# Rework of the transpose shares per quad, of the last block's route for quads 8 and 9, and of the closing normalisation from pairs to single quads

A Trainium2 kernel in raw Bass, reviewed for correctness before it was run.

## The reference

~~~python
import numpy as np
import jax
import jax.numpy as jnp
def _softmax(x, axis=-1):
    return jax.nn.softmax(x, axis=axis)
def _gelu(x):
    return jax.nn.gelu(x, approximate=True)
def _silu(x):
    return jax.nn.silu(x)
def _sigmoid(x):
    return jax.nn.sigmoid(x)
def _layernorm(x, axis=-1, eps=1e-05):
    m = jnp.mean(x, axis=axis, keepdims=True)
    v = jnp.var(x, axis=axis, keepdims=True)
    return (x - m) / jnp.sqrt(v + eps)
def _scatter_add(tgt, idx, src, axis=0):
    return tgt.at[idx].add(src)
def _segment_sum(src, seg, n):
    return jax.ops.segment_sum(src, seg, n)
kernel_name = 'mk_adj_resnorm_d1_adj_r2_208f80'
def setup_inputs(seed: int=0):
    np.random.seed(seed)
    _w = jnp.asarray
    def _rec_inputs():
        import jax
        import jax.numpy as jnp
        _gk = jax.random.key(seed)
        x = 0.0001732 + 1 * jax.random.normal(jax.random.fold_in(_gk, 1), (5120, 64), jnp.float32)
        _a = jax.random.bernoulli(jax.random.fold_in(_gk, 2), 0.00078125, (5120, 5120))
        _af = _a.astype(jnp.float32)
        _af = _af * jax.random.uniform(jax.random.fold_in(_gk, 3), (5120, 5120), jnp.float32, 0.05, 0.02)
        adj = _af
        return (x, adj)
    x, adj = _rec_inputs()
    def _L0_gnn_setup():
        import jax, jax.numpy as jnp
        import numpy as np
        N_USERS = 2048
        N_ITEMS = 3072
        EMB = 64
        LN_EPS = 1e-05
        key = jax.random.key(seed)
        ks = jax.random.split(key, 10)
        N = N_USERS + N_ITEMS
        ego = jax.random.normal(ks[0], (N, EMB), jnp.float32)
        adj = (jax.random.uniform(ks[1], (N, N), jnp.float32) < 0.01).astype(jnp.float32) * 0.02
        xav = float(np.sqrt(6.0 / (EMB + EMB)))
        W_u = jax.random.uniform(ks[2], (EMB, EMB), jnp.float32, -xav, xav)
        W_i = jax.random.uniform(ks[3], (EMB, EMB), jnp.float32, -xav, xav)
        diag_u = jax.random.uniform(ks[4], (N_USERS,), jnp.float32, 0.99, 1.01)
        diag_i = jax.random.uniform(ks[5], (N_ITEMS,), jnp.float32, 0.99, 1.01)
        par_u = jax.random.uniform(ks[6], (2,), jnp.float32, 0.0, 0.99)
        par_i = jax.random.uniform(ks[7], (2,), jnp.float32, 0.0, 0.99)
        ln_gamma = jnp.ones((EMB,), jnp.float32)
        ln_beta = jnp.zeros((EMB,), jnp.float32)
        return {'ego_embeddings': ego, 'adj': adj, 'W_u': W_u, 'diag_u': diag_u, 'par_u': par_u, 'W_i': W_i, 'diag_i': diag_i, 'par_i': par_i, 'ln_gamma': ln_gamma, 'ln_beta': ln_beta}
    _L0_gnn_all = _L0_gnn_setup()
    _L0_gnn_in = {k: v for k, v in _L0_gnn_all.items() if k in ('W_u', 'diag_u', 'par_u', 'W_i', 'diag_i', 'par_i', 'ln_gamma', 'ln_beta')}
    del _L0_gnn_all
    return {'x': x, 'adj': adj, 'L0_gnn_W_u': _L0_gnn_in['W_u'], 'L0_gnn_diag_u': _L0_gnn_in['diag_u'], 'L0_gnn_par_u': _L0_gnn_in['par_u'], 'L0_gnn_W_i': _L0_gnn_in['W_i'], 'L0_gnn_diag_i': _L0_gnn_in['diag_i'], 'L0_gnn_par_i': _L0_gnn_in['par_i'], 'L0_gnn_ln_gamma': _L0_gnn_in['ln_gamma'], 'L0_gnn_ln_beta': _L0_gnn_in['ln_beta']}
def reference(x, adj, L0_gnn_W_u, L0_gnn_diag_u, L0_gnn_par_u, L0_gnn_W_i, L0_gnn_diag_i, L0_gnn_par_i, L0_gnn_ln_gamma, L0_gnn_ln_beta):
    import jax
    import jax.numpy as jnp
    def _L0_gnn_ref(ego_embeddings, adj, W_u, diag_u, par_u, W_i, diag_i, par_i, ln_gamma, ln_beta):
        import jax, jax.numpy as jnp
        import numpy as np
        N_USERS = 2048
        N_ITEMS = 3072
        EMB = 64
        LN_EPS = 1e-05
        nu = diag_u.shape[0]
        res = ego_embeddings
        ego_u = ego_embeddings[:nu]
        ego_i = ego_embeddings[nu:]
        u = par_u[0] * par_u[1] * (diag_u[:, None] * ego_u @ W_u) + ego_u
        i = par_i[0] * par_i[1] * (diag_i[:, None] * ego_i @ W_i) + ego_i
        e = jnp.concatenate([u, i], axis=0)
        h = adj @ (adj.T @ e)
        mu = jnp.mean(h, axis=-1, keepdims=True)
        var = jnp.var(h, axis=-1, keepdims=True)
        out = (h - mu) * jax.lax.rsqrt(var + LN_EPS) * ln_gamma + ln_beta + res
        return out
    x = _layernorm(x + _L0_gnn_ref(x, adj, L0_gnn_W_u, L0_gnn_diag_u, L0_gnn_par_u, L0_gnn_W_i, L0_gnn_diag_i, L0_gnn_par_i, L0_gnn_ln_gamma, L0_gnn_ln_beta), axis=-1)
    return x
_drawn_inputs = setup_inputs
def setup_inputs(seed=0):
    import zlib
    import numpy as np
    out = dict(_drawn_inputs(seed))
    spreads = {'L0_gnn_ln_gamma': (1.0, 0.2), 'L0_gnn_ln_beta': (0.0, 0.1)}
    factors = {'L0_gnn_diag_u': 8.0, 'L0_gnn_W_i': 6.328, 'L0_gnn_diag_i': 8.0}
    for name, (base, spread) in spreads.items():
        noise = np.random.default_rng([zlib.crc32(name.encode()), seed]).standard_normal(out[name].shape)
        drawn = base * np.exp(spread * noise) if base else spread * noise
        out[name] = jnp.asarray(drawn.astype(out[name].dtype))
    for name, factor in factors.items():
        out[name] = (out[name] * factor).astype(out[name].dtype)
    return out
~~~

## The kernel before

This version passed the check below.

~~~python
from contextlib import ExitStack
import concourse.bass as bass
from concourse import mybir
F32 = mybir.dt.float32
BF16 = mybir.dt.bfloat16
ALU = mybir.AluOpType
ACT = mybir.ActivationFunctionType
AX_X = mybir.AxisListType.X
P = 128
S = 32
R = P // S
V = 4
QUAD = P * V
BLOCK = 512
M = BLOCK // P
EPS = 1e-5
PARTS = [(a, (a + d) % R) for d in range(R) for a in range(R)]
SHARES = ((8, 8, 0), (6, 6, 4))
T_AFTER = (4, 5)
def build(nc, x, adj, W_u, diag_u, par_u, W_i, diag_i, par_i, gamma, beta, out):
    N, D = x.shape
    NU = diag_u.shape[0]
    QUADS = N // QUAD
    PAIRS = QUADS // 2
    LAST = PAIRS - 1
    VQ = 2 * LAST
    BLOCKS = N // BLOCK
    UQ = NU // QUAD
    UP = UQ // 2
    G = 2 * V
    assert N % (2 * QUAD) == 0 and N % BLOCK == 0 and NU % (2 * QUAD) == 0 and 2 * D == P
    x_rows = x.rearrange("(q p v) f -> p q v f", p=P, v=V)
    out_rows = out.rearrange("(q p v) f -> p q v f", p=P, v=V)
    adj_rows = adj.rearrange("(q p v) c -> q p v c", p=P, v=V)
    with ExitStack() as ctx:
        def sb(name, shape, dt=F32):
            return ctx.enter_context(nc.sbuf_tensor(name, shape, dt))
        def sem(name):
            return ctx.enter_context(nc.semaphore(name))
        raw = sb("raw", [P, QUADS, V, BLOCK])
        adjT = sb("adjT", [P, QUADS, R, QUAD])
        squares = sb("squares", [P, 2, R, QUAD])
        x_sb = sb("x_sb", [P, QUADS, V, D])
        e_sb = sb("e_sb", [P, QUADS, V, D])
        tT_sb = sb("tT_sb", [P, BLOCK])
        t_sb = sb("t_sb", [P, M, D])
        ident = sb("ident", [P, P])
        centre = sb("centre", [P, 2, D])
        w2 = sb("w2", [P, 2, P])
        zeros = sb("zeros", [P, 512], BF16)
        scale = sb("scale", [P, QUADS, V])
        par = sb("par", [P, 2, 2])
        par01 = sb("par01", [P, 2])
        gb = sb("gb", [P, 2, D])
        eps = sb("eps", [P, 1])
        stat = sb("stat", [P, PAIRS, 7, G])
        xT = adjT[:, 2 * LAST:QUADS, :, :].rearrange("p q i n -> p (q i) n")[:, 0:PAIRS, :]
        yT = e_sb[:, :, :, :].rearrange("p (b q) v f -> p b (q v f)", q=2)
        hT = raw[:, 0:2, :, :].rearrange("p q v c -> p (q v) c")[:, 0:PAIRS, :]
        h_ps = ctx.enter_context(nc.psum_tensor("h_ps", [P, PAIRS, 512], F32))
        t_ps = ctx.enter_context(nc.psum_tensor("t_ps", [P, BLOCK], F32))
        tr_ps = ctx.enter_context(nc.psum_tensor("tr_ps", [P, 2, 512], F32))
        raw_loaded = [sem(f"raw_loaded{q}") for q in range(QUADS)]
        x_loaded = sem("x_loaded")
        w_loaded = sem("w_loaded")
        scale_loaded = sem("scale_loaded")
        gb_loaded = sem("gb_loaded")
        w2_zeroed = sem("w2_zeroed")
        ident_zeroed = sem("ident_zeroed")
        ident_ready = sem("ident_ready")
        centre_set = sem("centre_set")
        centre_ready = sem("centre_ready")
        constants_ready = sem("constants_ready")
        xT_done = sem("xT_done")
        xT_copied = sem("xT_copied")
        yT_done = sem("yT_done")
        yT_copied = sem("yT_copied")
        y_done = sem("y_done")
        y_scaled = sem("y_scaled")
        par_ready = sem("par_ready")
        scale_ready = sem("scale_ready")
        e_ready = sem("e_ready")
        x2_ready = sem("x2_ready")
        quad_gathered = sem("quad_gathered")
        pair_spread = sem("pair_spread")
        quad_squared = sem("quad_squared")
        vector_moved = sem("vector_moved")
        scalar_moved = sem("scalar_moved")
        rest_moved = [sem(f"rest_moved{k}") for k in range(2)]
        REST = 16 * SHARES[1][2]
        tile_turned = sem("tile_turned")
        tile_stored = sem("tile_stored")
        gather_done = sem("gather_done")
        gather_copied = sem("gather_copied")
        t_turned = sem("t_turned")
        t_ready = sem("t_ready")
        hT_copied = sem("hT_copied")
        h_centred = sem("h_centred")
        squared1 = sem("squared1")
        summed1 = sem("summed1")
        rooted1 = sem("rooted1")
        inverted1 = sem("inverted1")
        scaled1 = sem("scaled1")
        times_gamma = sem("times_gamma")
        affine_done = sem("affine_done")
        summed2 = sem("summed2")
        centred2 = sem("centred2")
        squared2 = sem("squared2")
        varied2 = sem("varied2")
        rooted2 = sem("rooted2")
        inverted2 = sem("inverted2")
        out_ready = sem("out_ready")
        out_stored = sem("out_stored")
        block = ctx.enter_context(nc.Block())
        def wait(eng, s, n):
            if not isinstance(n, int) or n > 0:
                eng.wait_ge(s, n)
        def couple(b, c):
            return 2 * b + c // 2, 2 * (c % 2)
        def first(j):
            return isinstance(j, int) and j == 0
        def later_quads(j):
            return range(T_AFTER[0 if first(j) else 1] + 1, VQ)
        def shares(j):
            v, a, d = SHARES[0 if first(j) else 1]
            return PARTS[:v], PARTS[v:v + a], PARTS[v + a:]
        def part(q, k, i, to):
            return squares[S * i:S * i + S, k, to, :], adjT[S * to:S * to + S, q, i, :]
        @block.sync
        def _(sp):
            def load(j, q):
                if q < VQ:
                    if isinstance(j, int) and j == 1:
                        sp.wait_ge(quad_gathered, q + 1)
                    wait(sp, quad_squared, (j - 1) * VQ + q + 1)
                else:
                    wait(sp, tile_turned, (j - 1) * G + V * (q - VQ + 1))
                sp.dma_start(raw[:, q, :, :], adj_rows[q, :, :, bass.ds(j * BLOCK, BLOCK)])\
                    .then_inc(raw_loaded[q], 16)
            def move(j, q):
                for i, to in shares(j)[2]:
                    src, dst = part(q, q % 2, i, to)
                    sp.dma_start(dst, src).then_inc(rest_moved[q % 2], 16)
            sp.dma_start(x_sb[:, :, :, :], x_rows).then_inc(x_loaded, 16)
            sp.wait_ge(w2_zeroed, 1)
            for k, w in enumerate((W_u, W_i)):
                for a in range(2):
                    sp.dma_start(w2[D * a:D * a + D, k, D * a:D * a + D], w).then_inc(w_loaded, 16)
            for q in range(QUADS):
                load(0, q)
            def whole_block(j):
                for q in range(QUADS):
                    load(j + 1, q)
                    if q < VQ and not first(j):
                        move(j, q)
            whole_block(0)
            with sp.Fori(1, BLOCKS - 1) as j:
                whole_block(j)
            for q in range(VQ):
                sp.wait_ge(quad_squared, (BLOCKS - 1) * VQ + q + 1)
                move(BLOCKS - 1, q)
            for b in range(PAIRS):
                sp.wait_ge(out_ready, b + 1)
                sp.dma_start(out_rows[:, 2 * b:2 * b + 2, :, :], e_sb[:, 2 * b:2 * b + 2, :, :])\
                    .then_inc(out_stored, 16)
            sp.wait_ge(out_stored, 16 * PAIRS)
        @block.gpsimd
        def _(pool):
            nc.gpsimd.memset(ident[:, :], 0.0).then_inc(ident_zeroed, 1)
            nc.gpsimd.memset(w2[:, :, :], 0.0).then_inc(w2_zeroed, 1)
            pool.wait_ge(ident_zeroed, 1)
            nc.gpsimd.affine_select(out=ident[:, :], in_=ident[:, :], compare_op=ALU.not_equal, fill=1.0,
                                    base=0, pattern=[[-1, P]], channel_multiplier=1).then_inc(ident_ready, 1)
            for b in range(PAIRS):
                pool.wait_ge(y_scaled, b + 1)
                s = e_sb[:, 2 * b:2 * b + 2, :, :]
                nc.gpsimd.tensor_tensor(s, s, x_sb[:, 2 * b:2 * b + 2, :, :], ALU.add).then_inc(e_ready, 1)
            for k, g in enumerate((gamma, beta)):
                pool.dma_start(gb[:, k, :], g.partition_broadcast(P)).then_inc(gb_loaded, 16)
            pool.wait_ge(e_ready, PAIRS)
            x2 = x_sb[:, :, :, :].rearrange("p q v f -> p (q v) f")
            nc.gpsimd.tensor_tensor(x2, x2, x2, ALU.add).then_inc(x2_ready, 1)
            pool.wait_ge(gb_loaded, 16 * 2)
            pool.wait_ge(x2_ready, 1)
            nc.gpsimd.tensor_tensor(x2, x2, gb[:, 1:2, :].to_broadcast([P, QUADS * V, D]), ALU.add)\
                .then_inc(x2_ready, 1)
            nc.gpsimd.memset(centre[:, :, :], 0.0).then_inc(centre_set, 1)
            pool.wait_ge(centre_set, 1)
            for a in range(2):
                nc.gpsimd.memset(centre[D * a:D * a + D, a, :], -1.0 / D).then_inc(centre_set, 1)
            pool.wait_ge(centre_set, 3)
            cc = centre[:, :, :].rearrange("p a f -> p (a f)")
            nc.gpsimd.tensor_tensor(cc, cc, ident[:, :], ALU.add).then_inc(centre_ready, 1)
            for b in range(PAIRS):
                pool.wait_ge(scaled1, b + 1)
                if b == 0:
                    pool.wait_ge(x2_ready, 2)
                z = e_sb[:, 2 * b:2 * b + 2, :, :].rearrange("p q v f -> p (q v) f")
                nc.gpsimd.tensor_tensor(z, z, gb[:, 0:1, :].to_broadcast([P, G, D]), ALU.mult).then_inc(times_gamma, 1)
                pool.wait_ge(times_gamma, b + 1)
                nc.gpsimd.tensor_tensor(z, z, x2[:, G * b:G * b + G, :], ALU.add).then_inc(affine_done, 1)
        @block.scalar
        def _(act):
            for k, p in enumerate((par_u, par_i)):
                act.dma_start(par[:, k, :], p.partition_broadcast(P)).then_inc(scale_loaded, 16)
            for a, b, d in ((0, UQ, diag_u), (UQ, QUADS, diag_i)):
                act.dma_start(scale[:, a:b, :], d.rearrange("(q p v) -> p q v", p=P, v=V)).then_inc(scale_loaded, 16)
            for b in range(PAIRS):
                act.wait_ge(xT_done, b + 1)
                nc.scalar.copy(xT[:, b, :], h_ps[:, b, :]).then_inc(xT_copied, 1)
            for b in range(PAIRS):
                act.wait_ge(yT_done, b + 1)
                nc.scalar.copy(yT[:, b, :], h_ps[:, b, :]).then_inc(yT_copied, 1)
            def move(j, q):
                act.wait_ge(quad_squared, j * VQ + q + 1)
                last = None
                for i, to in shares(j)[1]:
                    src, dst = part(q, q % 2, i, to)
                    before, last = last, nc.scalar.copy(dst, src)
                last.then_inc(scalar_moved, 1)
                if first(j):
                    before.then_inc(rest_moved[q % 2], REST)
            def store(j, u):
                act.wait_ge(tile_turned, j * G + u + 1)
                nc.scalar.copy(adjT[:, VQ + u // V, :, P * (u % V):P * (u % V) + P],
                               tr_ps[:, u % 2, :].rearrange("p (m r) -> p m r", r=P)).then_inc(tile_stored, 1)
            for q in range(VQ):
                if q not in later_quads(0):
                    move(0, q)
            for u in range(G):
                store(0, u)
            for q in later_quads(0):
                move(0, q)
            for q in range(VQ):
                if q not in later_quads(1):
                    move(1, q)
            with act.Fori(2, BLOCKS) as j:
                for u in range(G):
                    store(j - 1, u)
                for q in later_quads(1):
                    move(j - 1, q)
                for q in range(VQ):
                    if q not in later_quads(1):
                        move(j, q)
            for u in range(G):
                store(BLOCKS - 1, u)
            for q in later_quads(BLOCKS - 1):
                move(BLOCKS - 1, q)
            act.wait_ge(constants_ready, 2)
            def rows(b):
                return e_sb[:, 2 * b:2 * b + 2, :, :].rearrange("p q v f -> p (q v f)")
            def root(b, of, to):
                return nc.scalar.activation(stat[:, b, to, :], stat[:, b, of, :], ACT.Sqrt,
                                            bias=eps[:, :], scale=1.0 / D)
            for n in range(PAIRS + 2):
                if n < PAIRS:
                    act.wait_ge(pair_spread, PAIRS * (BLOCKS - 1) + n + 1)
                    nc.scalar.copy(hT[:, n, :], h_ps[:, n, :]).then_inc(hT_copied, 1)
                    act.wait_ge(h_centred, n + 1)
                    nc.scalar.activation(rows(n), h_ps[:, n, :], ACT.Square).then_inc(squared1, 1)
                    act.wait_ge(summed1, n + 1)
                    root(n, 0, 1).then_inc(rooted1, 1)
                if 0 <= n - 1 < PAIRS:
                    act.wait_ge(centred2, n)
                    nc.scalar.activation(h_ps[:, n - 1, :], rows(n - 1), ACT.Square).then_inc(squared2, 1)
                if 0 <= n - 2:
                    act.wait_ge(varied2, n - 1)
                    root(n - 2, 4, 5).then_inc(rooted2, 1)
        @block.vector
        def _(dve):
            nc.vector.memset(zeros[:, :], 0.0).then_inc(constants_ready, 1)
            nc.vector.memset(eps[:, :], EPS).then_inc(constants_ready, 1)
            def square(j, q):
                k = q % 2
                dve.wait_ge(raw_loaded[q], 16 * (j + 1))
                if k == 0 and not first(j):
                    dve.wait_ge(pair_spread, (j - 1) * PAIRS + q // 2 + 1)
                n = j * VQ + q - 1
                wait(dve, vector_moved, n)
                wait(dve, scalar_moved, n)
                wait(dve, rest_moved[k], REST * (j * (VQ // 2) + q // 2))
                nc.vector.transpose(squares[:, k, :, :].rearrange("p t (a r) -> p a t r", r=S),
                                    raw[:, q, :, :].rearrange("p v (m t c) -> p (v m) t c", t=R, c=S))\
                    .then_inc(quad_squared, 1)
            def move(j, q):
                dve.wait_ge(quad_squared, j * VQ + q + 1)
                for i, to in shares(j)[0]:
                    src, dst = part(q, q % 2, i, to)
                    last = nc.vector.tensor_copy(dst, src)
                last.then_inc(vector_moved, 1)
            def finish_t(j):
                dve.wait_ge(gather_done, j + 1)
                nc.vector.tensor_copy(tT_sb[:, :], t_ps[:, :]).then_inc(gather_copied, 1)
                for half in range(2):
                    dve.wait_ge(t_turned, 2 * j + half + 1)
                    nc.vector.tensor_reduce(
                        t_sb[:, 2 * half:2 * half + 2, :],
                        tr_ps[:, half, 0:2 * P].rearrange("p (m s f) -> p m f s", m=2, s=2),
                        AX_X, ALU.add).then_inc(t_ready, 1)
            EARLY = range(1)
            for q in EARLY:
                square(0, q)
                move(0, q)
            dve.wait_ge(scale_loaded, 16 * 4)
            nc.vector.tensor_tensor(par01[:, :], par[:, :, 0], par[:, :, 1], ALU.mult).then_inc(par_ready, 1)
            dve.wait_ge(par_ready, 1)
            for k, (a, b) in enumerate(((0, UQ), (UQ, QUADS))):
                nc.vector.tensor_scalar(scale[:, a:b, :], scale[:, a:b, :], par01[:, k:k + 1], None,
                                        ALU.mult).then_inc(scale_ready, 1)
            dve.wait_ge(scale_ready, 2)
            for b in range(PAIRS):
                dve.wait_ge(y_done, b + 1)
                s = scale[:, 2 * b:2 * b + 2, :].rearrange("p q v -> p (q v)").unsqueeze(2).to_broadcast([P, G, D])
                nc.vector.tensor_tensor(e_sb[:, 2 * b:2 * b + 2, :, :].rearrange("p q v f -> p (q v) f"),
                                        h_ps[:, b, :].rearrange("p (g f) -> p g f", f=D), s,
                                        ALU.mult).then_inc(y_scaled, 1)
            def whole_block(j):
                for q in range(VQ):
                    if not (first(j) and q in EARLY):
                        square(j, q)
                        move(j, q)
                    if q + 1 == later_quads(j)[0]:
                        finish_t(j)
            whole_block(0)
            with dve.Fori(1, BLOCKS) as j:
                whole_block(j)
            def over_row(b, k):
                return stat[:, b, k, :].unsqueeze(2).to_broadcast([P, G, D])
            def bank(b):
                return h_ps[:, b, :].rearrange("p (g f) -> p g f", f=D)
            def rows(b):
                return e_sb[:, 2 * b:2 * b + 2, :, :].rearrange("p q v f -> p (q v) f")
            def first_norm(b):
                dve.wait_ge(squared1, b + 1)
                nc.vector.tensor_reduce(stat[:, b, 0, :], rows(b), AX_X, ALU.add).then_inc(summed1, 1)
                dve.wait_ge(rooted1, b + 1)
                nc.vector.reciprocal(stat[:, b, 2, :], stat[:, b, 1, :]).then_inc(inverted1, 1)
                dve.wait_ge(inverted1, b + 1)
                nc.vector.tensor_tensor(rows(b), bank(b), over_row(b, 2), ALU.mult).then_inc(scaled1, 1)
            def second_mean(b):
                dve.wait_ge(affine_done, b + 1)
                nc.vector.tensor_reduce(stat[:, b, 3, :], rows(b), AX_X, ALU.add).then_inc(summed2, 1)
                dve.wait_ge(summed2, b + 1)
                nc.vector.scalar_tensor_tensor(rows(b), over_row(b, 3), -1.0 / D, rows(b), ALU.mult, ALU.add)\
                    .then_inc(centred2, 1)
            def second_norm(b):
                dve.wait_ge(squared2, b + 1)
                nc.vector.tensor_reduce(stat[:, b, 4, :], bank(b), AX_X, ALU.add).then_inc(varied2, 1)
                dve.wait_ge(rooted2, b + 1)
                nc.vector.reciprocal(stat[:, b, 6, :], stat[:, b, 5, :]).then_inc(inverted2, 1)
                dve.wait_ge(inverted2, b + 1)
                nc.vector.tensor_tensor(rows(b), rows(b), over_row(b, 6), ALU.mult).then_inc(out_ready, 1)
            for n in range(PAIRS + 2):
                if n < PAIRS:
                    first_norm(n)
                if 0 <= n - 1 < PAIRS:
                    second_mean(n - 1)
                if 0 <= n - 2:
                    second_norm(n - 2)
        @block.tensor
        def _(pe):
            pe.wait_ge(ident_ready, 1)
            pe.wait_ge(x_loaded, 16)
            for b in range(PAIRS):
                for c in range(4):
                    q, v = couple(b, c)
                    last = nc.tensor.transpose(h_ps[:, b, P * c:P * c + P],
                                               x_sb[:, q, v:v + 2, :].rearrange("p v f -> p (v f)"), ident[:, :])
                last.then_inc(xT_done, 1)
            pe.wait_ge(w_loaded, 16 * 4)
            for b in range(PAIRS):
                pe.wait_ge(xT_copied, b + 1)
                nc.tensor.matmul(h_ps[:, b, :], w2[:, 0 if b < UP else 1, :], xT[:, b, :],
                                 start=True, stop=True).then_inc(yT_done, 1)
            for b in range(PAIRS):
                pe.wait_ge(yT_copied, b + 1)
                for c in range(4):
                    last = nc.tensor.transpose(h_ps[:, b, P * c:P * c + P], yT[:, b, P * c:P * c + P], ident[:, :])
                last.then_inc(y_done, 1)
            def gather(j, b, c):
                q, v = couple(b, c)
                if c % 2 == 0:
                    pe.wait_ge(raw_loaded[q], 16 * (j + 1))
                for k in range(2):
                    last = nc.tensor.matmul(t_ps[D * k:D * k + D, :], e_sb[:, q, v + k, :], raw[:, q, v + k, :],
                                            start=(b == 0 and c == 0), stop=(b == LAST and c == 3))
                if b == LAST and c == 3:
                    last.then_inc(gather_done, 1)
                elif c % 2 == 1 and b < LAST and isinstance(j, int):
                    last.then_inc(quad_gathered, 1)
            def turn_tile(j, u):
                if u >= 2:
                    pe.wait_ge(tile_stored, j * G + u - 1)
                for m in range(M):
                    last = nc.tensor.transpose(tr_ps[:, u % 2, P * m:P * m + P],
                                               raw[:, VQ + u // V, u % V, P * m:P * m + P], ident[:, :])
                last.then_inc(tile_turned, 1)
            def turn_t(j, half):
                if half == 0:
                    pe.wait_ge(gather_copied, j + 1)
                pe.wait_ge(tile_stored, j * G + half + 1)
                for m in range(2):
                    last = nc.tensor.transpose(tr_ps[:, half, P * m:P * m + P],
                                               tT_sb[:, P * (2 * half + m):P * (2 * half + m + 1)], ident[:, :])
                last.then_inc(t_turned, 1)
            def spread(j, b, m):
                if m == 0 and b < LAST:
                    pe.wait_ge(vector_moved, j * VQ + 2 * b + 2)
                    pe.wait_ge(scalar_moved, j * VQ + 2 * b + 2)
                    for k in range(2):
                        pe.wait_ge(rest_moved[k], REST * (j * (VQ // 2) + b + 1))
                if m == 0 and b == LAST:
                    pe.wait_ge(tile_stored, (j + 1) * G)
                for k in range(2):
                    if b < LAST:
                        cols = adjT[:, 2 * b + k, :, :].rearrange("p i (v m r) -> p m v i r", v=V, m=M)[:, m, :, :, :]
                    else:
                        cols = adjT[:, 2 * b + k, m, :]
                    last = nc.tensor.matmul(h_ps[D * k:D * k + D, b, :], t_sb[:, m, :], cols,
                                            start=False, stop=(m == M - 1), skip_group_check=True)
                if m == M - 1:
                    last.then_inc(pair_spread, 1)
            def turn_over(j, more):
                def gather_more(c):
                    if more:
                        gather(j + 1, 0, c)
                turn_tile(j, 0)
                turn_tile(j, 1)
                turn_t(j, 0)
                turn_t(j, 1)
                gather_more(0)
                for half in range(2):
                    pe.wait_ge(t_ready, 2 * j + half + 1)
                    turn_tile(j, 2 + half)
                gather_more(1)
                turn_tile(j, 4)
                spread(j, 0, 0)
                turn_tile(j, 5)
                gather_more(2)
                spread(j, 0, 1)
                turn_tile(j, 6)
                gather_more(3)
                spread(j, 0, 2)
                turn_tile(j, 7)
                spread(j, 0, 3)
            for b in range(PAIRS):
                pe.wait_ge(e_ready, b + 1)
                for c in range(4):
                    gather(0, b, c)
            pe.wait_ge(constants_ready, 2)
            for b in range(PAIRS):
                nc.tensor.matmul(h_ps[:, b, :], zeros[:, 0:P], zeros[:, :], start=True, stop=True)
            with pe.Fori(1, BLOCKS) as j:
                turn_over(j - 1, True)
                for b in range(1, PAIRS):
                    for c in range(4):
                        gather(j, b, c)
                        spread(j - 1, b, c)
            def centre_h(b):
                if b == 0:
                    pe.wait_ge(centre_ready, 1)
                pe.wait_ge(hT_copied, b + 1)
                rows = h_ps[:, b, :].rearrange("p (s v f) -> p v s f", s=2, v=V)
                for v in range(V):
                    last = nc.tensor.matmul(rows[:, v, :, :], hT[:, b, P * v:P * v + P], centre[:, :, :],
                                            start=True, stop=True)
                last.then_inc(h_centred, 1)
            turn_over(BLOCKS - 1, False)
            for b in range(1, PAIRS):
                for m in range(M):
                    spread(BLOCKS - 1, b, m)
                centre_h(b - 1)
            centre_h(LAST)
_NAMES = ["x", "adj", "L0_gnn_W_u", "L0_gnn_diag_u", "L0_gnn_par_u", "L0_gnn_W_i", "L0_gnn_diag_i",
          "L0_gnn_par_i", "L0_gnn_ln_gamma", "L0_gnn_ln_beta"]
def kernel(**inputs):
    import numpy as np
    import concourse.bacc as bacc
    from concourse.bass_utils import run_bass_kernel_spmd
    nc = bacc.Bacc("TRN2", target_bir_lowering=False, num_devices=1)
    arrays, args = {}, []
    for name in _NAMES:
        a = np.ascontiguousarray(inputs[name])
        arrays[f"in_{name}"] = a
        args.append(nc.dram_tensor(f"in_{name}", a.shape, mybir.dt.from_np(a.dtype), kind="ExternalInput").ap())
    out = nc.dram_tensor("out_0", inputs["x"].shape, F32, kind="ExternalOutput").ap()
    build(nc, *args, out)
    r = run_bass_kernel_spmd(nc, [arrays], core_ids=[0])
    return r.results[0]["out_0"]
~~~

## The change

The change balances the engines better at both ends of the kernel. In block 0, quads from `LOADED` on also give four of their sixteen part moves to the DMA queue, and ScalarE interleaves its part copies with its tile stores. In the last block quads 8 and 9 take the VectorE transpose route instead of TensorE, so both routes now store `adjT` in one layout. The two closing layer norms run quad by quad instead of pair by pair, so that ScalarE, VectorE, GpSimd and the output DMAs overlap at a finer grain.

~~~diff
--- before.py
+++ after.py
@@ -15,8 +15,9 @@
 M = BLOCK // P
 EPS = 1e-5
 PARTS = [(a, (a + d) % R) for d in range(R) for a in range(R)]
 SHARES = ((8, 8, 0), (6, 6, 4))
+LOADED = 5
 T_AFTER = (4, 5)
 def build(nc, x, adj, W_u, diag_u, par_u, W_i, diag_i, par_i, gamma, beta, out):
     N, D = x.shape
     NU = diag_u.shape[0]
@@ -52,9 +53,9 @@
         par = sb("par", [P, 2, 2])
         par01 = sb("par01", [P, 2])
         gb = sb("gb", [P, 2, D])
         eps = sb("eps", [P, 1])
-        stat = sb("stat", [P, PAIRS, 7, G])
+        stat = sb("stat", [P, QUADS, 7, V])
         xT = adjT[:, 2 * LAST:QUADS, :, :].rearrange("p q i n -> p (q i) n")[:, 0:PAIRS, :]
         yT = e_sb[:, :, :, :].rearrange("p (b q) v f -> p b (q v f)", q=2)
         hT = raw[:, 0:2, :, :].rearrange("p q v c -> p (q v) c")[:, 0:PAIRS, :]
         h_ps = ctx.enter_context(nc.psum_tensor("h_ps", [P, PAIRS, 512], F32))
@@ -118,12 +119,18 @@
         def couple(b, c):
             return 2 * b + c // 2, 2 * (c % 2)
         def first(j):
             return isinstance(j, int) and j == 0
+        def last_block(j):
+            return isinstance(j, int) and j == BLOCKS - 1
+        def early_quads(j):
+            return range(T_AFTER[0 if first(j) else 1] + 1)
         def later_quads(j):
-            return range(T_AFTER[0 if first(j) else 1] + 1, VQ)
-        def shares(j):
-            v, a, d = SHARES[0 if first(j) else 1]
+            return range(T_AFTER[0 if first(j) else 1] + 1, QUADS if last_block(j) else VQ)
+        def early_shares(j, q):
+            return first(j) and q < LOADED
+        def shares(j, q):
+            v, a, d = SHARES[0 if early_shares(j, q) else 1]
             return PARTS[:v], PARTS[v:v + a], PARTS[v + a:]
         def part(q, k, i, to):
             return squares[S * i:S * i + S, k, to, :], adjT[S * to:S * to + S, q, i, :]
         @block.sync
@@ -137,9 +144,9 @@
                     wait(sp, tile_turned, (j - 1) * G + V * (q - VQ + 1))
                 sp.dma_start(raw[:, q, :, :], adj_rows[q, :, :, bass.ds(j * BLOCK, BLOCK)])\
                     .then_inc(raw_loaded[q], 16)
             def move(j, q):
-                for i, to in shares(j)[2]:
+                for i, to in shares(j, q)[2]:
                     src, dst = part(q, q % 2, i, to)
                     sp.dma_start(dst, src).then_inc(rest_moved[q % 2], 16)
             sp.dma_start(x_sb[:, :, :, :], x_rows).then_inc(x_loaded, 16)
             sp.wait_ge(w2_zeroed, 1)
@@ -150,21 +157,20 @@
                 load(0, q)
             def whole_block(j):
                 for q in range(QUADS):
                     load(j + 1, q)
-                    if q < VQ and not first(j):
+                    if q < VQ:
                         move(j, q)
             whole_block(0)
             with sp.Fori(1, BLOCKS - 1) as j:
                 whole_block(j)
-            for q in range(VQ):
+            for q in range(QUADS):
                 sp.wait_ge(quad_squared, (BLOCKS - 1) * VQ + q + 1)
                 move(BLOCKS - 1, q)
-            for b in range(PAIRS):
-                sp.wait_ge(out_ready, b + 1)
-                sp.dma_start(out_rows[:, 2 * b:2 * b + 2, :, :], e_sb[:, 2 * b:2 * b + 2, :, :])\
-                    .then_inc(out_stored, 16)
-            sp.wait_ge(out_stored, 16 * PAIRS)
+            for q in range(QUADS):
+                sp.wait_ge(out_ready, q + 1)
+                sp.dma_start(out_rows[:, q, :, :], e_sb[:, q, :, :]).then_inc(out_stored, 16)
+            sp.wait_ge(out_stored, 16 * QUADS)
         @block.gpsimd
         def _(pool):
             nc.gpsimd.memset(ident[:, :], 0.0).then_inc(ident_zeroed, 1)
             nc.gpsimd.memset(w2[:, :, :], 0.0).then_inc(w2_zeroed, 1)
@@ -190,16 +196,16 @@
                 nc.gpsimd.memset(centre[D * a:D * a + D, a, :], -1.0 / D).then_inc(centre_set, 1)
             pool.wait_ge(centre_set, 3)
             cc = centre[:, :, :].rearrange("p a f -> p (a f)")
             nc.gpsimd.tensor_tensor(cc, cc, ident[:, :], ALU.add).then_inc(centre_ready, 1)
-            for b in range(PAIRS):
-                pool.wait_ge(scaled1, b + 1)
-                if b == 0:
-                    pool.wait_ge(x2_ready, 2)
-                z = e_sb[:, 2 * b:2 * b + 2, :, :].rearrange("p q v f -> p (q v) f")
-                nc.gpsimd.tensor_tensor(z, z, gb[:, 0:1, :].to_broadcast([P, G, D]), ALU.mult).then_inc(times_gamma, 1)
-                pool.wait_ge(times_gamma, b + 1)
-                nc.gpsimd.tensor_tensor(z, z, x2[:, G * b:G * b + G, :], ALU.add).then_inc(affine_done, 1)
+            pool.wait_ge(x2_ready, 2)
+            for q in range(QUADS):
+                pool.wait_ge(scaled1, q + 1)
+                z = e_sb[:, q, :, :]
+                nc.gpsimd.tensor_tensor(z, z, gb[:, 0:1, :].to_broadcast([P, V, D]), ALU.mult).then_inc(times_gamma, 1)
+                pool.wait_ge(times_gamma, q + 1)
+                nc.gpsimd.tensor_tensor(z, z, x_sb[:, q, :, :], ALU.add).then_inc(affine_done, 1)
+        HELD = 3
         @block.scalar
         def _(act):
             for k, p in enumerate((par_u, par_i)):
                 act.dma_start(par[:, k, :], p.partition_broadcast(P)).then_inc(scale_loaded, 16)
@@ -210,60 +216,68 @@
                 nc.scalar.copy(xT[:, b, :], h_ps[:, b, :]).then_inc(xT_copied, 1)
             for b in range(PAIRS):
                 act.wait_ge(yT_done, b + 1)
                 nc.scalar.copy(yT[:, b, :], h_ps[:, b, :]).then_inc(yT_copied, 1)
-            def move(j, q):
-                act.wait_ge(quad_squared, j * VQ + q + 1)
-                last = None
-                for i, to in shares(j)[1]:
-                    src, dst = part(q, q % 2, i, to)
-                    before, last = last, nc.scalar.copy(dst, src)
-                last.then_inc(scalar_moved, 1)
-                if first(j):
-                    before.then_inc(rest_moved[q % 2], REST)
+            def move(j, q, a=0, b=R * R):
+                mine = shares(j, q)[1]
+                for n in range(a, min(b, len(mine))):
+                    if n == 0:
+                        act.wait_ge(quad_squared, j * VQ + q + 1)
+                    src, dst = part(q, q % 2, *mine[n])
+                    copied = nc.scalar.copy(dst, src)
+                    if n == len(mine) - 2 and early_shares(j, q):
+                        copied.then_inc(rest_moved[q % 2], REST)
+                    if n == len(mine) - 1:
+                        copied.then_inc(scalar_moved, 1)
             def store(j, u):
                 act.wait_ge(tile_turned, j * G + u + 1)
-                nc.scalar.copy(adjT[:, VQ + u // V, :, P * (u % V):P * (u % V) + P],
-                               tr_ps[:, u % 2, :].rearrange("p (m r) -> p m r", r=P)).then_inc(tile_stored, 1)
-            for q in range(VQ):
-                if q not in later_quads(0):
-                    move(0, q)
-            for u in range(G):
-                store(0, u)
-            for q in later_quads(0):
-                move(0, q)
-            for q in range(VQ):
-                if q not in later_quads(1):
-                    move(1, q)
+                nc.scalar.copy(adjT[:, VQ + u // V, :, (u % V) * P:(u % V) * P + P].rearrange("p i (m r) -> p m i r", m=M),
+                               tr_ps[:, u % 2, :].rearrange("p (m i r) -> p m i r", m=M, i=R)).then_inc(tile_stored, 1)
+            def early(j):
+                for q in early_quads(j)[:-1]:
+                    move(j, q)
+                move(j, early_quads(j)[-1], 0, HELD)
+            def over(j):
+                store(j, 0)
+                store(j, 1)
+                move(j, early_quads(j)[-1], HELD)
+                store(j, 2)
+                store(j, 3)
+                for u in range(V, G):
+                    move(j, later_quads(j)[0], 2 * (u - V), 2 * (u - V) + 2)
+                    store(j, u)
+                move(j, later_quads(j)[0], 2 * V)
+                for q in later_quads(j)[1:]:
+                    move(j, q)
+            early(0)
+            over(0)
+            early(1)
             with act.Fori(2, BLOCKS) as j:
-                for u in range(G):
-                    store(j - 1, u)
-                for q in later_quads(1):
-                    move(j - 1, q)
-                for q in range(VQ):
-                    if q not in later_quads(1):
-                        move(j, q)
-            for u in range(G):
-                store(BLOCKS - 1, u)
+                over(j - 1)
+                early(j)
+            move(BLOCKS - 1, early_quads(BLOCKS - 1)[-1], HELD)
             for q in later_quads(BLOCKS - 1):
                 move(BLOCKS - 1, q)
             act.wait_ge(constants_ready, 2)
-            def rows(b):
-                return e_sb[:, 2 * b:2 * b + 2, :, :].rearrange("p q v f -> p (q v f)")
-            def root(b, of, to):
-                return nc.scalar.activation(stat[:, b, to, :], stat[:, b, of, :], ACT.Sqrt,
+            def rows(q):
+                return e_sb[:, q, :, :].rearrange("p v f -> p (v f)")
+            def bank(q):
+                return h_ps[:, q // 2, 256 * (q % 2):256 * (q % 2) + 256]
+            def root(q, of, to):
+                return nc.scalar.activation(stat[:, q, to, :], stat[:, q, of, :], ACT.Sqrt,
                                             bias=eps[:, :], scale=1.0 / D)
-            for n in range(PAIRS + 2):
-                if n < PAIRS:
-                    act.wait_ge(pair_spread, PAIRS * (BLOCKS - 1) + n + 1)
-                    nc.scalar.copy(hT[:, n, :], h_ps[:, n, :]).then_inc(hT_copied, 1)
-                    act.wait_ge(h_centred, n + 1)
-                    nc.scalar.activation(rows(n), h_ps[:, n, :], ACT.Square).then_inc(squared1, 1)
+            for n in range(QUADS + 2):
+                if n < QUADS:
+                    if n % 2 == 0:
+                        act.wait_ge(pair_spread, PAIRS * (BLOCKS - 1) + n // 2 + 1)
+                        nc.scalar.copy(hT[:, n // 2, :], h_ps[:, n // 2, :]).then_inc(hT_copied, 1)
+                        act.wait_ge(h_centred, n // 2 + 1)
+                    nc.scalar.activation(rows(n), bank(n), ACT.Square).then_inc(squared1, 1)
                     act.wait_ge(summed1, n + 1)
                     root(n, 0, 1).then_inc(rooted1, 1)
-                if 0 <= n - 1 < PAIRS:
+                if 0 <= n - 1 < QUADS:
                     act.wait_ge(centred2, n)
-                    nc.scalar.activation(h_ps[:, n - 1, :], rows(n - 1), ACT.Square).then_inc(squared2, 1)
+                    nc.scalar.activation(bank(n - 1), rows(n - 1), ACT.Square).then_inc(squared2, 1)
                 if 0 <= n - 2:
                     act.wait_ge(varied2, n - 1)
                     root(n - 2, 4, 5).then_inc(rooted2, 1)
         @block.vector
@@ -283,9 +297,9 @@
                                     raw[:, q, :, :].rearrange("p v (m t c) -> p (v m) t c", t=R, c=S))\
                     .then_inc(quad_squared, 1)
             def move(j, q):
                 dve.wait_ge(quad_squared, j * VQ + q + 1)
-                for i, to in shares(j)[0]:
+                for i, to in shares(j, q)[0]:
                     src, dst = part(q, q % 2, i, to)
                     last = nc.vector.tensor_copy(dst, src)
                 last.then_inc(vector_moved, 1)
             def finish_t(j):
@@ -296,10 +310,10 @@
                     nc.vector.tensor_reduce(
                         t_sb[:, 2 * half:2 * half + 2, :],
                         tr_ps[:, half, 0:2 * P].rearrange("p (m s f) -> p m f s", m=2, s=2),
                         AX_X, ALU.add).then_inc(t_ready, 1)
-            EARLY = range(1)
-            for q in EARLY:
+            LANDED = range(1)
+            for q in LANDED:
                 square(0, q)
                 move(0, q)
             dve.wait_ge(scale_loaded, 16 * 4)
             nc.vector.tensor_tensor(par01[:, :], par[:, :, 0], par[:, :, 1], ALU.mult).then_inc(par_ready, 1)
@@ -314,47 +328,51 @@
                 nc.vector.tensor_tensor(e_sb[:, 2 * b:2 * b + 2, :, :].rearrange("p q v f -> p (q v) f"),
                                         h_ps[:, b, :].rearrange("p (g f) -> p g f", f=D), s,
                                         ALU.mult).then_inc(y_scaled, 1)
             def whole_block(j):
-                for q in range(VQ):
-                    if not (first(j) and q in EARLY):
+                for q in early_quads(j):
+                    if not (first(j) and q in LANDED):
                         square(j, q)
                         move(j, q)
-                    if q + 1 == later_quads(j)[0]:
-                        finish_t(j)
+                finish_t(j)
+                for q in later_quads(j):
+                    square(j, q)
+                    move(j, q)
             whole_block(0)
-            with dve.Fori(1, BLOCKS) as j:
+            with dve.Fori(1, BLOCKS - 1) as j:
                 whole_block(j)
-            def over_row(b, k):
-                return stat[:, b, k, :].unsqueeze(2).to_broadcast([P, G, D])
-            def bank(b):
-                return h_ps[:, b, :].rearrange("p (g f) -> p g f", f=D)
-            def rows(b):
-                return e_sb[:, 2 * b:2 * b + 2, :, :].rearrange("p q v f -> p (q v) f")
-            def first_norm(b):
-                dve.wait_ge(squared1, b + 1)
-                nc.vector.tensor_reduce(stat[:, b, 0, :], rows(b), AX_X, ALU.add).then_inc(summed1, 1)
-                dve.wait_ge(rooted1, b + 1)
-                nc.vector.reciprocal(stat[:, b, 2, :], stat[:, b, 1, :]).then_inc(inverted1, 1)
-                dve.wait_ge(inverted1, b + 1)
-                nc.vector.tensor_tensor(rows(b), bank(b), over_row(b, 2), ALU.mult).then_inc(scaled1, 1)
-            def second_mean(b):
-                dve.wait_ge(affine_done, b + 1)
-                nc.vector.tensor_reduce(stat[:, b, 3, :], rows(b), AX_X, ALU.add).then_inc(summed2, 1)
-                dve.wait_ge(summed2, b + 1)
-                nc.vector.scalar_tensor_tensor(rows(b), over_row(b, 3), -1.0 / D, rows(b), ALU.mult, ALU.add)\
+            whole_block(BLOCKS - 1)
+            def over_row(q, k):
+                return stat[:, q, k, :].unsqueeze(2).to_broadcast([P, V, D])
+            def bank(q):
+                return h_ps[:, q // 2, 256 * (q % 2):256 * (q % 2) + 256].rearrange("p (v f) -> p v f", f=D)
+            def first_norm(q):
+                rows = e_sb[:, q, :, :]
+                dve.wait_ge(squared1, q + 1)
+                nc.vector.tensor_reduce(stat[:, q, 0, :], rows, AX_X, ALU.add).then_inc(summed1, 1)
+                dve.wait_ge(rooted1, q + 1)
+                nc.vector.reciprocal(stat[:, q, 2, :], stat[:, q, 1, :]).then_inc(inverted1, 1)
+                dve.wait_ge(inverted1, q + 1)
+                nc.vector.tensor_tensor(rows, bank(q), over_row(q, 2), ALU.mult).then_inc(scaled1, 1)
+            def second_mean(q):
+                rows = e_sb[:, q, :, :]
+                dve.wait_ge(affine_done, q + 1)
+                nc.vector.tensor_reduce(stat[:, q, 3, :], rows, AX_X, ALU.add).then_inc(summed2, 1)
+                dve.wait_ge(summed2, q + 1)
+                nc.vector.scalar_tensor_tensor(rows, over_row(q, 3), -1.0 / D, rows, ALU.mult, ALU.add)\
                     .then_inc(centred2, 1)
-            def second_norm(b):
-                dve.wait_ge(squared2, b + 1)
-                nc.vector.tensor_reduce(stat[:, b, 4, :], bank(b), AX_X, ALU.add).then_inc(varied2, 1)
-                dve.wait_ge(rooted2, b + 1)
-                nc.vector.reciprocal(stat[:, b, 6, :], stat[:, b, 5, :]).then_inc(inverted2, 1)
-                dve.wait_ge(inverted2, b + 1)
-                nc.vector.tensor_tensor(rows(b), rows(b), over_row(b, 6), ALU.mult).then_inc(out_ready, 1)
-            for n in range(PAIRS + 2):
-                if n < PAIRS:
+            def second_norm(q):
+                rows = e_sb[:, q, :, :]
+                dve.wait_ge(squared2, q + 1)
+                nc.vector.tensor_reduce(stat[:, q, 4, :], bank(q), AX_X, ALU.add).then_inc(varied2, 1)
+                dve.wait_ge(rooted2, q + 1)
+                nc.vector.reciprocal(stat[:, q, 6, :], stat[:, q, 5, :]).then_inc(inverted2, 1)
+                dve.wait_ge(inverted2, q + 1)
+                nc.vector.tensor_tensor(rows, rows, over_row(q, 6), ALU.mult).then_inc(out_ready, 1)
+            for n in range(QUADS + 2):
+                if n < QUADS:
                     first_norm(n)
-                if 0 <= n - 1 < PAIRS:
+                if 0 <= n - 1 < QUADS:
                     second_mean(n - 1)
                 if 0 <= n - 2:
                     second_norm(n - 2)
         @block.tensor
@@ -397,50 +415,45 @@
                 last.then_inc(tile_turned, 1)
             def turn_t(j, half):
                 if half == 0:
                     pe.wait_ge(gather_copied, j + 1)
-                pe.wait_ge(tile_stored, j * G + half + 1)
+                if not last_block(j):
+                    pe.wait_ge(tile_stored, j * G + half + 1)
                 for m in range(2):
                     last = nc.tensor.transpose(tr_ps[:, half, P * m:P * m + P],
                                                tT_sb[:, P * (2 * half + m):P * (2 * half + m + 1)], ident[:, :])
                 last.then_inc(t_turned, 1)
             def spread(j, b, m):
-                if m == 0 and b < LAST:
+                if m == 0 and (b < LAST or last_block(j)):
                     pe.wait_ge(vector_moved, j * VQ + 2 * b + 2)
                     pe.wait_ge(scalar_moved, j * VQ + 2 * b + 2)
                     for k in range(2):
                         pe.wait_ge(rest_moved[k], REST * (j * (VQ // 2) + b + 1))
-                if m == 0 and b == LAST:
+                elif m == 0:
                     pe.wait_ge(tile_stored, (j + 1) * G)
                 for k in range(2):
-                    if b < LAST:
-                        cols = adjT[:, 2 * b + k, :, :].rearrange("p i (v m r) -> p m v i r", v=V, m=M)[:, m, :, :, :]
-                    else:
-                        cols = adjT[:, 2 * b + k, m, :]
+                    cols = adjT[:, 2 * b + k, :, :].rearrange("p i (v m r) -> p m v i r", v=V, m=M)[:, m, :, :, :]
                     last = nc.tensor.matmul(h_ps[D * k:D * k + D, b, :], t_sb[:, m, :], cols,
                                             start=False, stop=(m == M - 1), skip_group_check=True)
                 if m == M - 1:
                     last.then_inc(pair_spread, 1)
-            def turn_over(j, more):
-                def gather_more(c):
-                    if more:
-                        gather(j + 1, 0, c)
+            def turn_over(j):
                 turn_tile(j, 0)
                 turn_tile(j, 1)
                 turn_t(j, 0)
                 turn_t(j, 1)
-                gather_more(0)
+                gather(j + 1, 0, 0)
                 for half in range(2):
                     pe.wait_ge(t_ready, 2 * j + half + 1)
                     turn_tile(j, 2 + half)
-                gather_more(1)
+                gather(j + 1, 0, 1)
                 turn_tile(j, 4)
                 spread(j, 0, 0)
                 turn_tile(j, 5)
-                gather_more(2)
+                gather(j + 1, 0, 2)
                 spread(j, 0, 1)
                 turn_tile(j, 6)
-                gather_more(3)
+                gather(j + 1, 0, 3)
                 spread(j, 0, 2)
                 turn_tile(j, 7)
                 spread(j, 0, 3)
             for b in range(PAIRS):
@@ -450,9 +463,9 @@
             pe.wait_ge(constants_ready, 2)
             for b in range(PAIRS):
                 nc.tensor.matmul(h_ps[:, b, :], zeros[:, 0:P], zeros[:, :], start=True, stop=True)
             with pe.Fori(1, BLOCKS) as j:
-                turn_over(j - 1, True)
+                turn_over(j - 1)
                 for b in range(1, PAIRS):
                     for c in range(4):
                         gather(j, b, c)
                         spread(j - 1, b, c)
@@ -464,13 +477,16 @@
                 for v in range(V):
                     last = nc.tensor.matmul(rows[:, v, :, :], hT[:, b, P * v:P * v + P], centre[:, :, :],
                                             start=True, stop=True)
                 last.then_inc(h_centred, 1)
-            turn_over(BLOCKS - 1, False)
-            for b in range(1, PAIRS):
+            turn_t(BLOCKS - 1, 0)
+            turn_t(BLOCKS - 1, 1)
+            pe.wait_ge(t_ready, 2 * BLOCKS)
+            for b in range(PAIRS):
                 for m in range(M):
                     spread(BLOCKS - 1, b, m)
-                centre_h(b - 1)
+                if b > 0:
+                    centre_h(b - 1)
             centre_h(LAST)
 _NAMES = ["x", "adj", "L0_gnn_W_u", "L0_gnn_diag_u", "L0_gnn_par_u", "L0_gnn_W_i", "L0_gnn_diag_i",
           "L0_gnn_par_i", "L0_gnn_ln_gamma", "L0_gnn_ln_beta"]
 def kernel(**inputs):
~~~

## The check

The check is the build for the chip, then a run in the instruction-level simulator with its race detector on. The run must end, and the outputs must be finite and agree with the reference within bounds. The ways it can end:

A. it passes
B. a data race: two accesses to the same memory (SBUF, PSUM or DRAM) that nothing orders, a PSUM bank conflict among them
C. a semaphore race: a wait that different increments can meet, or an increment or clear that is not ordered with a wait and can change what the wait sees
D. deadlock or hang: instructions wait on each other for ever, whether the build finds the cycle, the simulator stops, or the run times out
E. NaN or inf turns up in an output or on the way
F. wrong values: finite, but they differ from the reference by more than the check allows
G. a read of memory that was never written or still holds another tile's data, or an access out of bounds
H. the build refuses the kernel: no space, an operand or instruction that the hardware rules do not allow, or a check of the builder such as low-precision accumulation
I. the chip stops the program with an error

## The review, before the run

Numbers used: QUADS 10, PAIRS 5, VQ 8, BLOCKS 10, R = M = V = 4.

**Layout of `adjT` for quads 8 and 9: safe.** The new `store` writes `adjT[c, q, i, v*128+m*32+r]` from `tr_ps[c, m*128+i*32+r]`, which is `raw[32i+r, q, v, 128m+c]`. The VectorE transpose plus `part` gives the same element. The single `cols` view in `spread` is therefore right for both routes.

**`rest_moved` in block 0: safe.** ScalarE adds 64 for q 0–4 and the DMAs add 4×16 for q 5–7. SP's `move(0, 5)` follows `quad_squared >= 6`. `square(0, 5)` had already waited for `rest_moved[1] >= 128`, so the two kinds of increment cannot mix. For q 6 the wait is 192 on `rest_moved[0]`, met by q 0, 2 and 4.

**Counts in block 9: safe.**
- `square(9, 8)` waits for `pair_spread >= 45`, `vector_moved >= 79`, `scalar_moved >= 79` and `rest_moved[0] >= 2560`. All are reachable.
- `spread(9, 4, 0)` waits for 82 moves and 64·41 on each `rest_moved`. SP now moves all ten quads.
- `tile_turned` and `tile_stored` stop at 72, and nothing waits for more.

**`turn_t` without its wait in block 9: safe.** `spread(8, 4, 0)` already waited for `tile_stored >= 72`, earlier in TensorE's order.

**Progress: safe.** In `over(j)`, `store(j, 0)` and `store(j, 1)` need only tiles turned after the gather. The held copies of the last early quad follow, then stores 2 and 3, which need `t_ready`. VectorE reaches `finish_t` with `scalar_moved` only through the quad two earlier. No cycle was found, in the loops or at either end.

**Reuse of `raw` as `hT`, and of `e_sb`: safe.** `pair_spread` in block 9 follows every gather, and the squares of quads 0 and 1.

**The tail, PSUM banks: least trusted.** `h_ps` has one 2 KiB bank per pair. Both `bank(q)` helpers use `h_ps[:, q // 2, 256 * (q % 2):...]`, so quads 2b and 2b+1 now share a bank. The pipeline was staggered for items in different banks.

Take iteration n on both engines.
- VectorE runs `second_mean(n-1)`, which increments `centred2` to n. It then enters `second_norm(n-2)`. Its wait `squared2 >= n-1` was met by ScalarE's previous iteration. Next comes `tensor_reduce(stat[:, q, 4, :], bank(q), ...)`, a read of bank(n-2).
- ScalarE wakes on `act.wait_ge(centred2, n)` and issues `nc.scalar.activation(bank(n - 1), rows(n - 1), ACT.Square)`, a write of bank(n-1).

Nothing orders one against the other. For n = 2, quads 0 and 1 are both in `h_ps[:, 0, :]`. ScalarE writes columns 256–511 while VectorE reads columns 0–255, on all 128 partitions. The same happens at n = 4, 6, 8 and 10.

Before the change, n-1 and n-2 were different pairs and so different banks.

There is an earlier case too. In iteration 0 ScalarE has no `centred2` wait, so after `root(0, 0, 1)` it goes straight to the Square read of `bank(1)`. VectorE meanwhile goes from `rooted1` through the reciprocal to the `scaled1` multiply, which reads `bank(0)`. Those are two unordered reads of bank 0. For odd n ≥ 3 the `centred2` wait in the previous iteration closes this.

The Trainium skill's PSUM page says that two engines on one bank and quadrant at once collide even at disjoint columns, reads against reads included. The bytes themselves are disjoint, so a check by address alone would miss it. A check by bank would not.

**Numerics, shapes, initialisation: safe.** `stat` is `[P, QUADS, 7, V]`, the row sums cover 64 values, and `bank(q)` matches the `(s v f)` order written by `centre_h`.

Chances: A 17%, B 74%, C 2%, D 3%, E 0%, F 1%, G 1%, H 1%, I 1%.

Forecast: B

## The result

The version failed with a data race.

~~~text
PsumBankConflict: PSUM bank conflict (core 0): DVE READ(h_ps) and the earlier Activation READ(h_ps) both use PSUM bank 0, partitions 0-31, and nothing orders them: the earlier instruction is Activation instruction #592 and engine DVE is only synchronized with Activation instructions through #591. Two engines may not access one 2048-byte PSUM bank within the same 32-partition quadrant at the same time, reads included and whether or not their bytes overlap (here partitions 0-127 on Activation and 0-127 on DVE): the bank is one single-ported RAM per partition and the hardware does not arbitrate. On trn2 the NEFF runs to completion and NRT reports TRAINIUM_NC_ERROR_TYPE_PSUM_COLLISION (NRT_EXEC_COMPLETED_WITH_ERR, code 1004), a colliding read can return corrupted data and a colliding Activation or DVE write is mostly dropped; measured for every pairing of a PE write, an Activation read or write and a DVE read or write in one block, clean across quadrants and across banks. Order the two with a semaphore wait, or put them on different banks. (neuron-cc's scheduler fences such pairs, in a pass concourse does not run; Tile serializes the accesses to each PSUM bank.)
Prior Instruction I-668 : ACT Activation out=[dt.float32@e_sb_set+256:[[2560, 128], [1, 256]]] in=[dt.float32@h_ps_set+256:[[2560, 128], [1, 256]], 0, 1, 0] func=ActivationFunctionType.Square  update:S[squared1]++1
Current Instruction I-1180 : DVE TensorTensor wait:S[inverted1]>=1 out=[dt.float32@e_sb_set:[[2560, 128], [1, 256]]] in=[dt.float32@h_ps_set:[[2560, 128], [1, 256]], dt.float32@stat_set+8:[[280, 128], [1, 4], [0, 64]]] op=AluOpType.mult  update:S[scaled1]++1
  F
~~~

## The repair

A later version passed the same check. Against the failing version:

~~~diff
--- before.py
+++ after.py
@@ -57,6 +57,7 @@
         stat = sb("stat", [P, QUADS, 7, V])
         xT = adjT[:, 2 * LAST:QUADS, :, :].rearrange("p q i n -> p (q i) n")[:, 0:PAIRS, :]
         yT = e_sb[:, :, :, :].rearrange("p (b q) v f -> p b (q v f)", q=2)
+        squares2 = raw[:, 2:4, :, :].rearrange("p q v (a n) -> p (q v a) n", a=2)[:, 0:QUADS, :]
         hT = raw[:, 0:2, :, :].rearrange("p q v c -> p (q v) c")[:, 0:PAIRS, :]
         h_ps = ctx.enter_context(nc.psum_tensor("h_ps", [P, PAIRS, 512], F32))
         t_ps = ctx.enter_context(nc.psum_tensor("t_ps", [P, BLOCK], F32))
@@ -260,8 +261,6 @@
             act.wait_ge(constants_ready, 2)
             def rows(q):
                 return e_sb[:, q, :, :].rearrange("p v f -> p (v f)")
-            def bank(q):
-                return h_ps[:, q // 2, 256 * (q % 2):256 * (q % 2) + 256]
             def root(q, of, to):
                 return nc.scalar.activation(stat[:, q, to, :], stat[:, q, of, :], ACT.Sqrt,
                                             bias=eps[:, :], scale=1.0 / D)
@@ -271,12 +270,13 @@
                         act.wait_ge(pair_spread, PAIRS * (BLOCKS - 1) + n // 2 + 1)
                         nc.scalar.copy(hT[:, n // 2, :], h_ps[:, n // 2, :]).then_inc(hT_copied, 1)
                         act.wait_ge(h_centred, n // 2 + 1)
-                    nc.scalar.activation(rows(n), bank(n), ACT.Square).then_inc(squared1, 1)
+                        nc.scalar.activation(e_sb[:, n:n + 2, :, :].rearrange("p q v f -> p (q v f)"),
+                                             h_ps[:, n // 2, :], ACT.Square).then_inc(squared1, 1)
                     act.wait_ge(summed1, n + 1)
                     root(n, 0, 1).then_inc(rooted1, 1)
                 if 0 <= n - 1 < QUADS:
                     act.wait_ge(centred2, n)
-                    nc.scalar.activation(bank(n - 1), rows(n - 1), ACT.Square).then_inc(squared2, 1)
+                    nc.scalar.activation(squares2[:, n - 1, :], rows(n - 1), ACT.Square).then_inc(squared2, 1)
                 if 0 <= n - 2:
                     act.wait_ge(varied2, n - 1)
                     root(n - 2, 4, 5).then_inc(rooted2, 1)
@@ -347,7 +347,7 @@
                 return h_ps[:, q // 2, 256 * (q % 2):256 * (q % 2) + 256].rearrange("p (v f) -> p v f", f=D)
             def first_norm(q):
                 rows = e_sb[:, q, :, :]
-                dve.wait_ge(squared1, q + 1)
+                dve.wait_ge(squared1, q // 2 + 1)
                 nc.vector.tensor_reduce(stat[:, q, 0, :], rows, AX_X, ALU.add).then_inc(summed1, 1)
                 dve.wait_ge(rooted1, q + 1)
                 nc.vector.reciprocal(stat[:, q, 2, :], stat[:, q, 1, :]).then_inc(inverted1, 1)
@@ -363,7 +363,7 @@
             def second_norm(q):
                 rows = e_sb[:, q, :, :]
                 dve.wait_ge(squared2, q + 1)
-                nc.vector.tensor_reduce(stat[:, q, 4, :], bank(q), AX_X, ALU.add).then_inc(varied2, 1)
+                nc.vector.tensor_reduce(stat[:, q, 4, :], squares2[:, q, :].rearrange("p (v f) -> p v f", f=D), AX_X, ALU.add).then_inc(varied2, 1)
                 dve.wait_ge(rooted2, q + 1)
                 nc.vector.reciprocal(stat[:, q, 6, :], stat[:, q, 5, :]).then_inc(inverted2, 1)
                 dve.wait_ge(inverted2, q + 1)
~~~

## Which parts matter

Each of these was run through the same check:

- only the part of the repair at lines 60 to 60 (from `hT = raw[:, 0:2, :, :].rearrange("p q v c -> p (q v) c")[:, 0:PAIRS, :`) of the failing version: failed with a data race, as before
- only the part of the repair at lines 274 to 274 (from `nc.scalar.activation(rows(n), bank(n), ACT.Square).then_inc(squared1, `) of the failing version: deadlocked ("DeadlockException: Deadlock detected! / simulate(): machine quiescent with 57 timeline(s) still parked — deadlock: /   core 0 I-1177: parked on SemWait { wait: SyncWait { sync_type: semaphore, id: 145, ant_name: Some("squared1"), wait_mode: sem_ge_imm, wait_value: Some(2), wait_reg: None }, receive_overhead_ns: 7 }")
- only the part of the repair at lines 350 to 350 (from `dve.wait_ge(squared1, q + 1)`) of the failing version: failed with a data race, as before
- the repair without its part at lines 263 to 264 (from `def bank(q):`) of the failing version: passed the check
- the repair without its part at lines 350 to 350 (from `dve.wait_ge(squared1, q + 1)`) of the failing version: deadlocked ("DeadlockException: Deadlock detected! / simulate(): machine quiescent with 57 timeline(s) still parked — deadlock: /   core 0 I-1177: parked on SemWait { wait: SyncWait { sync_type: semaphore, id: 145, ant_name: Some("squared1"), wait_mode: sem_ge_imm, wait_value: Some(2), wait_reg: None }, receive_overhead_ns: 7 }")
- the repair without its part at lines 366 to 366 (from `nc.vector.tensor_reduce(stat[:, q, 4, :], bank(q), AX_X, ALU.add).then`) of the failing version: gave wrong values ("output 0 (5120, 64): relative error 7.908e+02 (under 2e-2 is asked for); farthest at (330, 23): 3870.390380859375 for 4.504878997802734")

## Why

**The fault.** After the change a work item of the closing norms is one quad, but a PSUM bank of `h_ps` still holds a pair. VectorE's and ScalarE's `bank(q)` both take `h_ps[:, q // 2, 256 * (q % 2):256 * (q % 2) + 256]`, so quads 0 and 1 are two halves of bank 0. The software pipeline lets ScalarE run one item ahead of VectorE. That was harmless while consecutive items were pairs in different banks.

**The reported pair.** The DVE instruction waits for `inverted1` at 1 and reads `h_ps` from offset 0, so it is the `scaled1` multiply of `first_norm(0)`. The Activation instruction reads `h_ps` at +256 and writes `e_sb` at +256, so it is the first Square of quad 1.

ScalarE's order at the start of the tail is Square(0), `root(0, 0, 1)`, Square(1). In iteration 0 the `centred2` branch is skipped, and for odd `n` neither `pair_spread` nor `h_centred` is waited for. Nothing therefore holds Square(1) back after the root.

VectorE waits for `rooted1` at 1, takes the reciprocal, then multiplies. That chain reaches ScalarE only as far as the root, which is the tool's "only synchronized with Activation instructions through #591". Square(1) is #592. Both read bank 0 on partitions 0–127, unordered.

**A second pair, from the code alone.** At n = 2 ScalarE writes `bank(1)` after `centred2` reaches 2. VectorE, having made that increment, reads `bank(0)` in `second_norm(0)`. The same holds at n = 4, 6, 8 and 10. No run shown isolates this pair.

**What the repair does.**
- Line 274 becomes one Square over the whole bank, done only for even `n`, ahead of the root. ScalarE then no longer reads bank 0 after `root(0)`, and the existing `rooted1` chain covers the Square. With this part alone the run passed the multiply of quad 0 without a conflict and then deadlocked.
- Line 350 must go with it, since `squared1` now rises once per pair. Without it, ScalarE in iteration 1 stands at `act.wait_ge(summed1, n + 1)` for 2, and its next `squared1` increment lies beyond that, in iteration 2. VectorE stands at `dve.wait_ge(squared1, q + 1)` for 2 in `first_norm(1)`, ahead of the `tensor_reduce` that would raise `summed1` to 2. Each waits for the other; both deadlock runs print the VectorE side of this, an instruction parked on `squared1` at 2. Line 350 alone leaves the race.
- The line with the second Square now writes `squares2` in SBUF, an overlay on `raw` quads 2 and 3, and line 366 reduces from there. This takes ScalarE's write out of the shared bank, which answers the second pair. Leaving out line 366 gave wrong values, not a race: VectorE then sums the centred values in `h_ps`, which nearly cancel, in place of the squares in `squares2`.
- The `squares2` definition changes nothing by itself. Deleting ScalarE's `bank` is tidying, since the repair passes without that deletion.

These lines cure the fault. The conflicting accesses are gone or ordered, and nothing is hidden from the checker.

**Not settled.** Lines 274 and 350 without the move to `squares2` were not run. By the code they would clear the reported pair and leave the n = 2 pair.

## On a chip

Yes, if the two accesses overlap in time: the Trainium skill's PSUM page says the hardware does not arbitrate, reports two reads of one bank and quadrant as colliding even at disjoint columns, and says the run then ends with status 1004 and readers mostly get wrong data. In the second pair a ScalarE write meets a VectorE read; the same page measured a write that collides only with a read as landing intact, so there it is the read that is at risk. Nothing shown times these instructions on a chip.

## The review in hindsight

The forecast was right, in letter and in place. The deciding step was to set the new item size against the bank size: "quads 2b and 2b+1 now share a bank. The pipeline was staggered for items in different banks." From there the review walked both engines through the iterations and asked which semaphore ordered each access to `h_ps`.

The pair the tool reported is the one it gave as "an earlier case too": Square of `bank(1)` against the `scaled1` multiply of `bank(0)`, with no `centred2` wait in iteration 0. It correctly limited that case to the start, since for odd n ≥ 3 the previous iteration's wait comes after the multiply.

It led with the n = 2 write against read, which stands later in program order. That pair follows from the code, but no run shown confirms it separately. The layout of `adjT`, the block 9 counts and `turn_t` without its wait, which it called safe, are unchanged in the version that passed.

## What to carry to other kernels

When a change cuts the work item of a pipeline in half, check whether neighbouring items now share a PSUM bank, and look again at every place where one engine runs ahead. Disjoint columns are not enough: two engines need an order per bank and quadrant, reads against reads included. Trace the first iterations separately, because waits that order the steady state may be skipped there. When an increment is merged to once per group and still adds 1, change every wait that counts it in the same edit, or the engines can deadlock.
